# Vision transformer encoder with attention and routed expert feed-forward layers

A Trainium2 kernel in raw Bass, and a series of changes to it. Each change is traced through the code, then its result is given.

`setup` loads masks, an identity and weights by DMA and splits the weights into F16 high and low halves on ScalarE and VectorE. Each `attention` phase then walks over the images in a software pipeline: `body` issues the projection and row-maximum jobs of image `t + 1`, the scores and value products of image `t`, and the output projection and normalisation of image `t - 1`. The `ffn` phases do the same over chunks of 384 tokens. Each engine has its own instruction stream. Shared SBUF tiles and PSUM banks are ordered between engines within a phase by counting semaphores such as `job_done`, `job_read`, `k_ready`, `st_ready` and `const_ready`, the last of which announces Pool's constant memsets.

## The inputs

The reference program's inputs, by name, type and shape:

~~~text
x: float32 [64, 224, 224, 3]
L0_tok_W: float32 [192, 768]
L0_tok_b: float32 [192]
L0_tok_cls_token: float32 [1, 1, 192]
L0_tok_pos_embed: float32 [1, 197, 192]
L0_attn_W_qkv: float32 [192, 576]
L0_attn_b_qkv: float32 [576]
L0_attn_W_out: float32 [192, 192]
L0_attn_b_out: float32 [192]
L0_ffn_Wg: float32 [192, 4]
L0_ffn_bg: float32 [4]
L0_ffn_W1: float32 [4, 192, 768]
L0_ffn_b1: float32 [4, 768]
L0_ffn_W2: float32 [4, 768, 192]
L0_ffn_b2: float32 [4, 192]
L1_attn_sc_token: float32 [1, 196, 192]
L1_attn_W_qkv: float32 [192, 576]
L1_attn_W_proj: float32 [192, 192]
L1_attn_b_proj: float32 [192]
L1_ffn_w1: float32 [192, 768]
L1_ffn_b1: float32 [768]
L1_ffn_w2: float32 [768, 192]
L1_ffn_b2: float32 [192]
L1_ffn_router_w: float32 [192, 3]
L1_ffn_router_b: float32 [3]
L1_ffn_w_down: float32 [3, 192, 8]
L1_ffn_w_up: float32 [3, 8, 192]
~~~

## The kernel

This version passes the check below. Parts that the changes do not touch are left out, as marked.

~~~python
import concourse.bass as bass
from concourse import mybir
from contextlib import ExitStack
F32 = mybir.dt.float32
F16 = mybir.dt.float16
ALU = mybir.AluOpType
ACT = mybir.ActivationFunctionType
AX = mybir.AxisListType
P = 128
E = 192
EA = 128
EB = E - EA
NT = 197
NSC = 196
T1 = NT - P
HEADS, HD = 12, 16
HG = 4
NG = HEADS // HG
KD = 768 // P
NEXP = 4
CT = 3
CHUNK = CT * P
EPS = 1e-5
C_HEAD, C_HEADHI, C_HEADONE, C_LO, C_HI, C_ROW1, C_ROW01, C_N = 0, 4, 8, 12, 13, 14, 15, 16
def wait(eng, semaphore, value):
    if isinstance(value, int) and value <= 0:
        return
    eng.wait_ge(semaphore, value)
def token_tiles(n):
    return [(0, P), (P, n - P)]
def five_passes(nc, out, xh, xl, wh, wl, cols, tok, x_stationary, first=True, last=True):
    pairs = [(xh[:, 0, tok], wh[:, 0, cols]), (xl[:, tok], wh[:, 0, cols]), (xh[:, 0, tok], wl[:, 0, cols]),
             (xh[:, 1, tok], wh[:, 1, cols]), (xh[:, 1, tok], wl[:, 1, cols])]
    for n, (x, w) in enumerate(pairs):
        l, r = (x, w) if x_stationary else (w, x)
        ins = nc.tensor.matmul(out, l, r, start=first and n == 0, stop=last and n == len(pairs) - 1)
    return ins
def run_steps(eng, n, body):
# ... lines 39 to 47 left out
def setup(nc, loads_all, consts_d, masks, ident, ident16, sem, sb, sums, scratch, fill_d, tokens):
    loads = [x for x in loads_all if x[1].dtype == F16]
    stage = [sb("stage0", [P, 6144], F32), sb("stage1", [P, 6144], F32)]
    staged, hi_done, lo_done, const_done = sem("staged"), sem("hi_done"), sem("lo_done"), sem("const_done")
    padded = sem("padded")
    with nc.Block() as block:
        @block.sync
        def _(sp):
            sp.dma_start(masks[:, :], consts_d[:, 0:C_N]).then_inc(const_done, 16)
            sp.dma_start(ident[:, :], consts_d[:, C_N:C_N + P]).then_inc(const_done, 16)
            direct = [x for x in loads_all if x[1].dtype == F32]
            for src, dst, _, _, _ in direct:
                sp.dma_start(dst, src).then_inc(const_done, 16)
            sp.wait_ge(const_done, 32 + 16 * len(direct))
            pads = scratch[0].shape[0] - tokens
            for n, h in enumerate(scratch if pads else []):
                for at in range(tokens, tokens + pads, P):
                    m = min(P, tokens + pads - at)
                    sp.dma_start(h[at:at + m, :], fill_d[0:m, 0, :]).then_inc(padded, 16)
            if pads:
                sp.wait_ge(padded, 16 * len(scratch) * -(-pads // P))
            for n, (src, hi, lo, size, rows) in enumerate(loads):
                if n >= 2:
                    sp.wait_ge(lo_done, n - 1)
                sp.dma_start(stage[n % 2][0:rows, 0:size], src).then_inc(staged, 16)
                sp.wait_ge(staged, 16 * (n + 1))
        @block.scalar
        def _(act):
            act.wait_ge(const_done, 16 * (2 + len(loads_all) - len(loads)))
            nc.scalar.activation(ident16[:, :], ident[:, :], ACT.Copy)
            for n, (src, hi, lo, size, rows) in enumerate(loads):
                act.wait_ge(staged, 16 * (n + 1))
                if lo is None:
                    nc.scalar.activation(hi, stage[n % 2][0:rows, 0:size], ACT.Copy,
                                         scale=masks[:, C_ROW1:C_ROW1 + 1]).then_inc(hi_done, 1)
                else:
                    nc.scalar.activation(hi, stage[n % 2][0:rows, 0:size], ACT.Copy).then_inc(hi_done, 1)
        @block.vector
        def _(dve):
            for n, (src, hi, lo, size, rows) in enumerate(loads):
                dve.wait_ge(hi_done, n + 1)
                target = hi if lo is None else lo
                nc.vector.tensor_tensor(target, stage[n % 2][0:rows, 0:size], hi, ALU.subtract).then_inc(lo_done, 1)
            dve.wait_ge(lo_done, len(loads))
            pos, tokb, addend = sums
            nc.vector.tensor_tensor(addend[:, :, :], pos[:, :, :], tokb[:, :, :], ALU.add)
def attention(nc, layer, NB, src_d, dst_d, W, masks, ident, ident16, sem, sb, pb):
    L0 = layer == 0
# ... lines 96 to 101 left out
    NK = len(ktiles)
    SLOTS = NG * NK
    NKEYS = NT if L0 else NT + NSC
    n_ = lambda s: f"a{layer}_{s}"
    xtok = [sb(n_(f"xtok{i}"), [P, 2, 256], F32) for i in range(2)]
    xres = [sb(n_(f"xres{i}"), [P, 2, E], F32) for i in range(2)]
    xh = [sb(n_(f"xh{i}"), [P, 2, NT], F16) for i in range(2)]
    xl = [sb(n_(f"xl{i}"), [P, NT], F16) for i in range(2)]
    patches = [sb(n_(f"patch{i}"), [P, KD, NT], F32) for i in range(2)] if L0 else None
    khi = sb(n_("khi"), [P, NG, NT], F16)
    khl = sb(n_("khl"), [P, NG, NT], F16)
    k1 = [sb(n_(f"k1_{i}"), [P, NG, HG, NT], F16) for i in range(2)]
    k2 = [sb(n_(f"k2_{i}"), [P, NG, HG, NT], F16) for i in range(2)]
    q1 = [sb(n_(f"q1_{i}"), [P, NG, NT], F16) for i in range(2)]
    ql = sb(n_("ql"), [P, NG, NT], F16)
    q2 = [sb(n_(f"q2_{i}"), [P, NG, NT], F16) for i in range(2)]
    vaug = [sb(n_(f"v{i}"), [P, 2, HEADS, 32], F32) for i in range(2)]
    nmax = sb(n_("nmax"), [P, 2, NG * P], F16)
    probs = [sb(n_(f"p{i}"), [P, HG, NT], F32) for i in range(2)]
    osb = [sb(n_(f"o{i}"), [P, NG, NT], F32) for i in range(2)]
# ... lines 122 to 138 left out
    F = [pb(n_(f"F{i}"), [P, 512], F32) for i in range(3)]
    S = [pb(n_(f"S{i}"), [P, 2, NT], F32) for i in range(2)]
    O = pb(n_("O"), [P, NT], F32)
    C = [pb(n_(f"C{i}"), [P, 512], F32) for i in range(2)]
# ... lines 143 to 147 left out
    J = -(-len(jobs) // 3) * 3
    pad = J - len(jobs)
    job_at = {j: n for n, j in enumerate(jobs)}
    JS = 6
# ... lines 152 to 199 left out
    MX = len(maxes)
    def nth(t, job):
        if isinstance(t, int) and t < 0:
            return sjobs.index(job) + 1 if t == -1 and job in sjobs else 0
        return base + t * J + job_at[job] + 1
    last_q, last_tok = ("Q", NG - 1), ("h0", 1)
    def loads_until(t, i):
        half = t // 2 if isinstance(t, int) else (t - i) // 2
        return 16 * ((1 if not L0 and i == 0 else 0) + DL * (half + 1))
    def run(eng, body):
        run_steps(eng, NB, body)
    DL = 1 if L0 else 4
# ... lines 212 to 214 left out
    with nc.Block() as block:
        @block.sync
        def _(sp):
            if not L0:
                sp.dma_start(sctok[:, :, :], W["sc_d"]).then_inc(loaded[0], 16)
                sp.wait_ge(loaded[0], 16)
            def load(t, i):
                if L0:
                    src = W["xp_d"][:, bass.ds(t, 1)] if not isinstance(t, int) else W["xp_d"][:, t:t + 1]
                    sp.dma_start(patches[i][:, :, :], src.rearrange("p a k t -> p (a k) t")).then_inc(loaded[i], 16)
                else:
                    a, b = rows(src_d, t), rows1(src_d, t)
                    sp.dma_start(xtok[i][:, 0, 0:E], a).then_inc(loaded[i], 16)
                    sp.dma_start(xtok[i][:, 0, E:256], a[:, EA:E]).then_inc(loaded[i], 16)
                    sp.dma_start(xtok[i][0:T1, 1, 0:E], b).then_inc(loaded[i], 16)
                    sp.dma_start(xtok[i][0:T1, 1, E:256], b[:, EA:E]).then_inc(loaded[i], 16)
            def step(t, i, more, tail):
                j = 1 - i
                if more:
                    if L0:
                        sp.wait_ge(job_done, nth(t, last_tok))
                    else:
                        sp.wait_ge(xres_ready, t + 1)
                        sp.wait_ge(job_done, nth(t, ("xT",)))
                    load(t + 2, i)
                if tail:
                    sp.wait_ge(h_ready, 2 * t)
                    sp.dma_start(rows(dst_d, t - 1), hout[j][:, 0, :]).then_inc(stored[j], 16)
                    sp.dma_start(rows1(dst_d, t - 1), hout[j][0:T1, 1, :]).then_inc(stored[j], 16)
            load(0, 0)
            load(1, 1)
            step(0, 0, NB > 2, False)
            if NB > 4:
                with sp.Fori(0, (NB - 4) // 2) as pair:
                    step(pair * 2 + 1, 1, True, True)
                    step(pair * 2 + 2, 0, True, True)
            for t in range(max(1, NB - 3), NB + 1):
                step(t, t % 2, t + 2 < NB, True)
            for i in range(2):
                sp.wait_ge(stored[i], 32 * (NB // 2))
        @block.tensor
        def _(pe):
            def bank_of(n):
                return F[n % 3]
            pe.wait_ge(const_ready, 1)
            def front_job(job, n, t, i, count, buffers, ntok, ctx=False):
                xt, xhi, xlo = buffers
                bank = bank_of(n)
                kind = job[0]
                tiles = token_tiles(ntok)
                wait(pe, job_read, count - 2)
                img = t + cx
                if kind == "h0":
                    if job[1] == 0:
                        pe.wait_ge(loaded[i], loads_until(t, i))
                    t0, m = tiles[job[1]]
                    for k in range(KD):
                        ins = nc.tensor.matmul(bank[0:m, 0:E], patches[i][:, k, t0:t0 + m], W["wtok"][:, k, :],
                                               start=k == 0, stop=k == KD - 1)
                elif kind == "xT":
                    if L0:
                        pe.wait_ge(job_read, nth(t, last_tok))
                    elif not ctx:
                        pe.wait_ge(loaded[i], loads_until(t, i))
                    else:
                        pe.wait_ge(loaded[0], 16)
                    for f, col in ((0, 0), (EA, ntok)):
                        for tt, (t0, m) in enumerate(tiles):
                            ins = nc.tensor.transpose(bank[:, col + t0:col + t0 + m], xt[0:m, tt, f:f + P],
                                                      ident[0:m, 0:m])
                elif kind in "KQ":
                    if kind == "K" and job[1] == 0:
                        pe.wait_ge(job_read, nth(t, ("xT",)))
                    cols = kcol(job[1]) if kind == "K" else qcol(job[1])
                    ins = five_passes(nc, bank[:, 0:ntok], xhi, xlo, wh, wl, cols, slice(0, ntok), False)
                elif kind == "V":
                    for tt, (t0, m) in enumerate(tiles):
                        ins = v_passes(bank[0:m, tt * E:tt * E + E], xhi, xlo, slice(t0, t0 + m), vcol, tt)
                elif kind == "max":
                    _, tt, g, pr = job
                    t0, m = tiles[tt]
                    if tt == 0 and pr == 0:
                        pe.wait_ge(k_ready, 3 * img + g + 1)
                        pe.wait_ge(hi_ready, 7 * t + 5 + g + 4 * cx)
                    q = q1[i][:, g, t0:t0 + m]
                    if L0:
                        ins = nc.tensor.matmul(bank[0:m, 0:2 * NT].rearrange("p (h k) -> p h k", h=2), q,
                                               k1[i][:, g, 2 * pr:2 * pr + 2, :], start=True, stop=True)
                    else:
                        nc.tensor.matmul(bank[0:m, 0:NT], q, k1[i][:, g, pr, :], start=True, stop=True)
                        ins = nc.tensor.matmul(bank[0:m, NT:NKEYS], q, k1s[:, g, pr, :], start=True, stop=True)
                else:
                    pe.wait_ge(job_read, nth(t, ("max", *maxes[-1])))
                    b16 = bank[:, 0:NG * P].bitcast(F16)
                    for g in range(NG):
                        for tt, (t0, m) in enumerate(tiles):
                            ins = nc.tensor.transpose(b16[:, 2 * P * g + t0:2 * P * g + t0 + m + m % 2],
                                                      nmax[0:m + m % 2, tt, P * g:P * g + P],
                                                      ident16[0:m + m % 2, 0:m + m % 2])
                return ins
            def v_passes(out, xhi, xlo, tok, cols, tt):
                pairs = [(xhi[:, 0, tok], wh[:, 0, cols]), (xlo[:, tok], wh[:, 0, cols]),
                         (xhi[:, 0, tok], wl[:, 0, cols]), (xhi[:, 1, tok], wh[:, 1, cols]),
                         (xhi[:, 1, tok], wl[:, 1, cols])]
                for n, (l, rr) in enumerate(pairs):
                    ins = nc.tensor.matmul(out, l, rr, start=n == 0 and tt == 0, stop=n == 4,
                                           skip_group_check=True)
                return ins
            if not L0:
                for n, job in enumerate(sjobs):
                    ins = front_job(job, n, -1, 0, n, (sctok, xh[1], xl[1]), NSC, ctx=True)
                    ins.then_inc(job_done, 1 + (spad if n == len(sjobs) - 1 else 0))
            def body(t, i, front, core, tail):
                j = 1 - i
                for step in plan(front, core, tail):
                    if step[0] == "job":
                        job = step[1]
                        n = job_at[job]
                        ins = front_job(job, n, t + 1, j, base + (t + 1) * J + n, (xtok[j], xh[j], xl[j]), NT)
                        ins.then_inc(job_done, 1 + (pad if n == len(jobs) - 1 else 0))
                    elif step[0] == "scores":
                        n = step[1]
# ... lines 337 to 383 left out
        def _(act):
            def front(job, t, i, count, xhi, ntok, ctx=False):
                kind, bank = job[0], F[(job_at[job] if not ctx else sjobs.index(job)) % 3]
                if kind == "xT":
                    act.wait_ge(job_done, count + 1)
                    src = bank[:, 0:2 * ntok].rearrange("p (a t) -> p a t", a=2)
                    nc.scalar.activation(xhi[:, :, 0:ntok], src, ACT.Copy).then_inc(hi_ready, 1)
                elif kind == "K":
                    g = job[1]
                    act.wait_ge(job_done, count + 1)
                    if g == 0:
                        wait(act, job_read, nth(t - 1, ("K", NG - 1)))
                    nc.scalar.activation(khi[:, g, 0:ntok], bank[:, 0:ntok], ACT.Identity,
                                         bias=bk_lo[:, g:g + 1],
                                         scale=masks[:, C_LO:C_LO + 1]).then_inc(hi_ready, 1)
                elif kind == "Q":
                    g = job[1]
                    act.wait_ge(job_done, count + 1)
                    nc.scalar.activation(q1[i][:, g, :], bank[:, 0:NT], ACT.Identity,
                                         bias=W["bqk"][:, g:g + 1]).then_inc(hi_ready, 1)
            act.wait_ge(bias_ready, 1)
            if not L0:
                for n, job in enumerate(sjobs):
                    front(job, -1, 0, n, xh[1], NSC, ctx=True)
            def body(t, i, has_front, core, tail):
                j = 1 - i
                def copy_out(n):
                    act.wait_ge(pv_done, t * SLOTS + n + 1)
                    nc.scalar.activation(osb[i][:, n // NK, :], O[:, :], ACT.Copy).then_inc(o_ready, 1)
                for step in plan(has_front, core, tail):
                    if step[0] == "job":
                        front(step[1], t + 1, j, base + (t + 1) * J + job_at[step[1]], xh[j], NT)
                    elif step[0] == "scores":
                        n = step[1]
                        m = ktiles[n % NK][2]
                        for pr in range(2):
                            act.wait_ge(scores_done, 2 * (t * SLOTS + n) + pr + 1)
                            if pr == 0:
                                wait(act, pv_done, t * SLOTS + n - 1)
                            nc.scalar.activation(probs[n % 2][0:m, 2 * pr:2 * pr + 2, :], S[pr][0:m, :, :], ACT.Exp,
                                                 scale=scale).then_inc(probs_ready, 1)
                    elif step[0] == "pv":
                        if step[1] % NK == NK - 1:
                            copy_out(step[1])
                    elif step[1] == "oT":
                        act.wait_ge(oT_done, t)
                        src = C[0][:, 0:2 * NT].rearrange("p (a t) -> p a t", a=2)
                        wait(act, oproj_done, t - 1)
                        nc.scalar.activation(oh[:, :, :], src, ACT.Copy).then_inc(oh_ready, 1)
            run(act, body)
        @block.vector
        def _(dve):
            def front(job, t, i, count, buffers, ntok, kd, vd, ctx=False):
                xhi, xlo = buffers
                kind = job[0]
                n = job_at[job] if not ctx else sjobs.index(job)
                total, extra = (len(jobs), pad) if not ctx else (len(sjobs), spad)
                bank = F[n % 3]
                inc = 1 + (extra if n == total - 1 else 0)
# ... lines 443 to 458 left out
                elif kind == "K":
                    g = job[1]
                    dve.wait_ge(hi_ready, hbase + 2 + g)
                    wait(dve, k_ready, 3 * (img - 1) + g + 1)
                    nc.vector.scalar_tensor_tensor(khl[:, g, 0:ntok], bank[:, 0:ntok],
                                                   W["bqk"][:, NG + g:NG + g + 1], khi[:, g, 0:ntok],
                                                   ALU.add, ALU.subtract).then_inc(job_read, 1)
                elif kind == "Q":
# ... lines 467 to 485 left out
                    else:
                        src = bank[0:m, 0:NKEYS]
                        out = nmax[0:m, tt, P * g + 32 * pr + HD:P * g + 32 * pr + HD + 1]
                    with nc.allow_low_precision("a shift of the exponent, the same for all keys"):
                        nc.vector.tensor_reduce(out=out, in_=src, op=ALU.max, axis=AX.X,
                                                negate=True).then_inc(job_read, 1)
                else:
                    dve.wait_ge(job_done, count + 1)
                    dve.wait_ge(job_read, nth(t, last_q))
                    b16 = bank[:, 0:NG * P].bitcast(F16)
                    for g in range(NG):
                        ins = nc.vector.scalar_tensor_tensor(q2[i][:, g, :], ql[:, g, :], masks[:, C_HI:C_HI + 1],
                                                             b16[:, 2 * P * g:2 * P * g + NT], ALU.mult, ALU.add)
                    ins.then_inc(job_read, inc)
            nc.vector.tensor_scalar(bk_lo[:, :], W["bqk"][:, NG:2 * NG], masks[:, C_LO:C_LO + 1], None,
                                    ALU.mult).then_inc(bias_ready, 1)
            dve.wait_ge(const_ready, 1)
            if not L0:
                for n, job in enumerate(sjobs):
                    front(job, -1, 0, n, (xh[1], xl[1]), NSC, None, vs, ctx=True)
            def body(t, i, has_front, core, tail):
                j = 1 - i
                for step in plan(has_front, core, tail):
                    if step[0] == "job":
                        front(step[1], t + 1, j, base + (t + 1) * J + job_at[step[1]], (xh[j], xl[j]), NT, k1[j],
                              vaug[j])
                    elif step[0] != "tail":
                        continue
                    elif step[1] == "divide":
                        for tt, (t0, m) in enumerate(qtiles):
                            dve.wait_ge(div_done, 2 * (t - 1) + tt + 1)
                            o = C[tt][0:m, 0:NG * P].rearrange("p (h c) -> p h c", h=HEADS)
# ... lines 518 to 520 left out
                            nc.vector.tensor_tensor(otok[0:m, tt, 0:E].rearrange("p (h d) -> p h d", h=HEADS),
                                                    o[:, :, 0:HD], inv.broadcast_to([m, HEADS, HD]), ALU.mult)
                            nc.vector.tensor_tensor(otok[0:m, tt, E:256].rearrange("p (h d) -> p h d", h=HG),
                                                    o[:, EA // HD:, 0:HD],
                                                    inv[:, EA // HD:].broadcast_to([m, HG, HD]),
                                                    ALU.mult).then_inc(otok_ready, 1)
                    elif step[1] == "oT":
                        dve.wait_ge(oh_ready, t)
                        nc.vector.tensor_tensor(ol[:, :], C[0][:, 0:NT], oh[:, 0, :], ALU.subtract)
                        nc.vector.tensor_tensor(oh[EB:P, 1, :], C[0][EB:P, NT:2 * NT], oh[EB:P, 1, :],
                                                ALU.subtract).then_inc(ol_ready, 1)
                    elif step[1] == "oproj":
                        dve.wait_ge(oproj_done, t)
                        dve.wait_ge(xres_ready, t)
                        wait(dve, h_ready, 2 * (t - 1))
                        for tt, (t0, m) in enumerate(qtiles):
                            nc.vector.tensor_tensor(r[0:m, tt, :], C[1][0:m, tt * E:tt * E + E], xres[j][0:m, tt, :],
                                                    ALU.add).then_inc(r_ready, 1)
                        for tt, (t0, m) in enumerate(qtiles):
                            dve.wait_ge(r_ready, 2 * (t - 1) + tt + 1)
                            nc.vector.bn_stats(st6[0:m, tt, :], r[0:m, tt, :]).then_inc(st_ready, 1)
                        dve.wait_ge(st_ready, 6 * (t - 1) + 2)
                        nc.vector.memset(ve[:, :], 0.0)
                        for tt, (t0, m) in enumerate(qtiles):
                            nc.vector.bn_aggr(mv[0:m, tt, :], st6[0:m, tt, :]).then_inc(st_ready, 1)
                        for tt, (t0, m) in enumerate(qtiles):
                            dve.wait_ge(st_ready, 6 * (t - 1) + tt + 3)
                            nc.vector.tensor_scalar(ve[0:m, tt:tt + 1], mv[0:m, tt, 1:2], EPS, None,
                                                    ALU.add).then_inc(st_ready, 1)
                    elif step[1] == "norm":
                        dve.wait_ge(rstd_ready, 2 * t)
                        wait_stored(t, j)
                        for tt, (t0, m) in enumerate(qtiles):
                            nc.vector.tensor_scalar(hout[j][0:m, tt, :], r[0:m, tt, :], mv[0:m, tt, 0:1],
                                                    rstd[0:m, tt:tt + 1], ALU.subtract, ALU.mult).then_inc(h_ready, 1)
            def wait_stored(t, j):
                if isinstance(t, int):
                    wait(dve, stored[j], 32 * ((t - 1 - j) // 2))
                else:
                    dve.wait_ge(stored[j], (t - 1 - j) * 16)
            run(dve, body)
        @block.gpsimd
        def _(pool):
            pool.memset(nmax[:, :, :], 0.0)
            for v in vaug + ([] if L0 else [vs]):
                pool.memset(v[:, :, :, HD + 1:32], 0.0)
                pool.memset(v[:, :, :, HD:HD + 1], 1.0)
            pool.memset(mhalf[:, :], -0.5).then_inc(const_ready, 1)
            pool.wait_ge(const_ready, 1)
            def mask_keys(g, t, kd1, kd2, ntok):
                pool.wait_ge(job_read, nth(t, ("K", g)))
                for h in range(HG):
                    pool.tensor_tensor(kd1[:, g, h, 0:ntok], khl[:, g, 0:ntok],
                                       masks[:, C_HEAD + h:C_HEAD + h + 1].broadcast_to([P, ntok]), ALU.mult)
                    ins = pool.tensor_scalar(kd2[:, g, h, 0:ntok], khl[:, g, 0:ntok],
                                             masks[:, C_HEADHI + h:C_HEADHI + h + 1],
                                             masks[:, C_HEADONE + h:C_HEADONE + h + 1], ALU.mult, ALU.add)
                ins.then_inc(k_ready, 1)
            if not L0:
                for g in range(NG):
                    mask_keys(g, -1, k1s, k2s, NSC)
            def body(t, i, has_front, core, tail):
                j = 1 - i
                for step in plan(has_front, core, tail):
                    if step[0] == "job" and step[1][0] == "K":
                        mask_keys(step[1][1], t + 1, k1[j], k2[j], NT)
                    elif step[0] == "job" and step[1][0] == "nmaxT":
                        if L0:
                            pool.wait_ge(job_read, nth(t + 1, last_tok))
                        else:
                            pool.wait_ge(loaded[j], loads_until(t + 1, j))
                        wait(pool, r_ready, 2 * t)
                        for tt, (t0, m) in enumerate(qtiles):
                            ins = pool.tensor_tensor(xres[j][0:m, tt, :], xtok[j][0:m, tt, 0:E], W["bo"][0:m, :],
                                                     ALU.add)
                        ins.then_inc(xres_ready, 1)
                    elif step == ("tail", "oproj"):
                        for tt, (t0, m) in enumerate(qtiles):
                            pool.wait_ge(st_ready, 6 * (t - 1) + tt + 5)
                            wait(pool, h_ready, 2 * (t - 1))
                            pool.tensor_tensor(rstd[0:m, tt:tt + 1], ve[0:m, tt:tt + 1], mhalf[0:m, tt:tt + 1],
                                               ALU.pow).then_inc(rstd_ready, 1)
            run(pool, body)
def ffn(nc, layer, NC, src_d, dst_d, W, masks, ident, sem, sb, pb):
    L0 = layer == 0
    NE = NEXP if L0 else 1
    SL = NE * KD
    LAG = 2
    GC = 4 if L0 else 32
    NR = 3
    n_ = lambda s: f"f{layer}_{s}"
    w1h, w1l, w2h, w2l = W["w1h"], W["w1l"], W["w2h"], W["w2l"]
    xtok = [sb(n_(f"xtok{i}"), [P, CT, 256], F32) for i in range(2)]
    xh = [sb(n_(f"xh{i}"), [P, 2, CHUNK], F16) for i in range(2)]
    xl = [sb(n_(f"xl{i}"), [P, CHUNK], F16) for i in range(2)]
    hid = [sb(n_(f"hid{i}"), [P, CHUNK], F32) for i in range(2)]
# ... lines 617 to 642 left out
    U = [pb(n_(f"U{i}"), [P, CHUNK], F32) for i in range(2)]
    Y = [pb(n_(f"Y{i}"), [P, E], F32) for i in range(CT)]
    X = [pb(n_(f"X{i}"), [P, CHUNK], F32) for i in range(2)]
    G = pb(n_("G"), [P, CHUNK], F32)
# ... lines 647 to 667 left out
    GS = 7 if L0 else 19
    NS = 2 * CT + 1
    FRONT = 3
    LOWT = 4
    def loads_until(t, i):
        half = t // 2 if isinstance(t, int) else (t - i) // 2
        return 32 * (half + 1)
    def tok_view(d, t):
        s = slice(t * CHUNK, t * CHUNK + CHUNK) if isinstance(t, int) else bass.ds(t * CHUNK, CHUNK)
        return d[s, :].rearrange("(c p) f -> p c f", c=CT)
    def run(eng, body):
        run_steps(eng, NC, body)
    def carried(t, n, core, tail):
        if n >= LAG:
            return (t, n - LAG) if core else None
        return (t - 1, SL - LAG + n) if tail else None
    with nc.Block() as block:
        @block.sync
        def _(sp):
            def body(t, i, front, core, tail):
                j = 1 - i
                if front:
                    wait(sp, y_read, CT * NE * t)
                    v = tok_view(src_d, t + 1)
                    sp.dma_start(xtok[j][:, :, 0:E], v).then_inc(loaded[j], 16)
                    sp.dma_start(xtok[j][:, :, E:256], v[:, :, EA:E]).then_inc(loaded[j], 16)
                if tail:
                    sp.wait_ge(h_ready, CT * t)
                    sp.dma_start(tok_view(dst_d, t - 1), hout[j][:, :, :]).then_inc(stored[j], 16)
            run(sp, body)
            for i in range(2):
                sp.wait_ge(stored[i], 16 * ((NC + 1 - i) // 2))
        @block.tensor
        def _(pe):
            pe.wait_ge(const_ready, 1)
            def up(t, i, n):
                wait(pe, gelu_done, t * SL + n - 1)
                if n == 0:
                    pe.wait_ge(xl_ready, 2 * t + 2)
                five_passes(nc, U[n % 2][:, :], xh[i], xl[i], w1h, w1l, slice(n * P, n * P + P),
                            slice(0, CHUNK), False).then_inc(up_done, 1)
# ... lines 709 to 729 left out
            def transposes(t, i):
                pe.wait_ge(loaded[i], loads_until(t, i))
                for a in range(2):
                    wait(pe, xl_ready, 2 * (t - 1) + a + 1)
                    for c in range(CT):
                        ins = nc.tensor.transpose(X[a][:, c * P:c * P + P], xtok[i][:, c, a * EA:a * EA + P],
                                                  ident[:, :])
                    ins.then_inc(xT_done, 1)
# ... lines 738 to 756 left out
            def v5(out, i, tok, c):
                pairs = [(xh[i][:, 0, tok], W["wgh"][:, 0, :]), (xl[i][:, tok], W["wgh"][:, 0, :]),
                         (xh[i][:, 0, tok], W["wgl"][:, 0, :]), (xh[i][:, 1, tok], W["wgh"][:, 1, :]),
                         (xh[i][:, 1, tok], W["wgl"][:, 1, :])]
                for m, (l, r) in enumerate(pairs):
                    ins = nc.tensor.matmul(out, l, r, start=m == 0 and c == 0, stop=m == 4, skip_group_check=True)
                return ins
            transposes(0, 0)
            def shifted(t, i, front, core, tail):
                if not isinstance(t, int) or t >= 0:
                    body(t, i, front, core, tail)
            run(pe, shifted)
        @block.scalar
        def _(act):
            def split(t, i):
                for a in range(2):
                    act.wait_ge(xT_done, 2 * t + a + 1)
                    nc.scalar.activation(xh[i][:, a, :], X[a][:, :], ACT.Copy).then_inc(xh_ready, 1)
            def body(t, i, front, core, tail):
                j = 1 - i
                if core:
                    for n in range(SL):
                        act.wait_ge(up_done, t * SL + n + 1)
                        wait(act, hl_ready, t * SL + n - 1)
                        nc.scalar.activation(hid[n % 2][:, :], U[n % 2][:, :], ACT.Gelu,
                                             bias=W["b1"][:, n:n + 1]).then_inc(gelu_done, 1)
                        act.wait_ge(gelu_done, t * SL + n + 1)
                        act_free(t, n)
                        nc.scalar.activation(hh[n % 3][:, :], hid[n % 2][:, :], ACT.Copy).then_inc(hh_ready, 1)
                        if n == 0 and not L0:
                            act.wait_ge(gate_done, t + 1)
                            g = G[:, 0:CT * GC].rearrange("p (c k) -> p c k", c=CT)
                            wait(act, gate_step, GS * t)
                            nc.scalar.activation(low[:, :, :], g[:, :, 8:32], ACT.Gelu).then_inc(low_ready, 1)
                        if n == FRONT and front:
                            split(t + 1, j)
                        if n == LOWT and not L0:
                            act.wait_ge(lowT_done, t + 1)
                            nc.scalar.activation(lowT[i][:, :], G[0:32, :], ACT.Copy).then_inc(lowT_ready, 1)
            def act_free(t, n):
                m = t * SL + n - 3
                if isinstance(m, int) and m < 0:
                    return
                k = (n - 3) % KD
                e_before = (n - 3) // KD
                if k == KD - 1:
                    act.wait_ge(y_done, CT * (t * NE + e_before + 1))
                else:
                    act.wait_ge(down_done, (t * NE + e_before) * (KD - 1) + k + 1)
            split(0, 0)
            def shifted(t, i, front, core, tail):
                if not isinstance(t, int) or t >= 0:
                    body(t, i, front, core, tail)
            run(act, shifted)
        @block.vector
        def _(dve):
# ... lines 813 to 822 left out
                def then(ins):
                    s[0] += 1
                    ins.then_inc(gate_step, 1)
                    dve.wait_ge(gate_step, GS * t + s[0])
# ... lines 827 to 855 left out
            def body(t, i, front, core, tail):
                j = 1 - i
                for n in range(SL if core else LAG + 3):
# ... lines 859 to 871 left out
                    if tail and n == LAG + 2:
                        dve.wait_ge(rstd_ready, t)
                        wait_stored(t, j)
                        for c in range(CT):
                            nc.vector.tensor_scalar(hout[j][:, c, :], acc[:, c, :], mv[:, c, 0:1], rstd[:, c:c + 1],
                                                    ALU.subtract, ALU.mult).then_inc(h_ready, 1)
            def gate_all(t, i):
                k = gate(t, i)
# ... lines 880 to 882 left out
                def then(ins):
                    s[0] += 1
                    ins.then_inc(gate_step, 1)
                    dve.wait_ge(gate_step, GS * t + s[0])
                then(nc.vector.tensor_scalar(den[:, :], den[:, :], 1e-6, None, ALU.add))
                then(nc.vector.reciprocal(den[:, :], den[:, :]))
                then(nc.vector.tensor_tensor(comb[:, :, :], pr[:, :, :],
                                             den[:, :].unsqueeze(2).broadcast_to([P, CT, NR]), ALU.mult))
                then(nc.vector.tensor_tensor(lowc[:, :, 8:32].rearrange("p c (e r) -> p c e r", e=NR),
                                             low[:, :, :].rearrange("p c (e r) -> p c e r", e=NR),
                                             comb[:, :, :].unsqueeze(3).broadcast_to([P, CT, NR, 8]), ALU.mult))
                assert s[0] == GS, s[0]
            def combine(t, i, e):
                if e == 0:
                    wait(dve, h_ready, CT * t)
                for c in range(CT):
                    g = CT * (t * NE + e) + c
                    dve.wait_ge(y_done, g + 1)
                    if not L0:
                        nc.vector.tensor_tensor(acc[:, c, :], Y[c][:, :], xtok[i][:, c, 0:E], ALU.add).then_inc(y_read, 1)
                        continue
                    if e:
                        dve.wait_ge(y_read, g - CT + 1)
                    prev = acc[:, c, :] if e else xtok[i][:, c, 0:E]
                    nc.vector.scalar_tensor_tensor(acc[:, c, :], Y[c][:, :], chosen[i][:, c, e:e + 1], prev,
                                                   ALU.mult, ALU.add).then_inc(y_read, 1)
            def stats(t):
                for c in range(CT):
                    dve.wait_ge(y_read, CT * (t * NE + NE - 1) + c + 1)
                    nc.vector.bn_stats(st6[:, c, :], acc[:, c, :]).then_inc(st_ready, 1)
                dve.wait_ge(st_ready, NS * t + CT)
                nc.vector.memset(ve[:, :], 0.0)
                for c in range(CT):
                    nc.vector.bn_aggr(mv[:, c, :], st6[:, c, :]).then_inc(st_ready, 1)
                dve.wait_ge(st_ready, NS * t + 2 * CT)
                nc.vector.tensor_scalar(ve[:, :], mv[:, :, 1], EPS, None, ALU.add).then_inc(st_ready, 1)
            def wait_stored(t, j):
                if isinstance(t, int):
                    wait(dve, stored[j], 16 * ((t - 1 - j) // 2))
                else:
                    dve.wait_ge(stored[j], (t - 1 - j) * 8)
            dve.wait_ge(const_ready, 1)
            split(0, 0)
            def shifted(t, i, front, core, tail):
                if not isinstance(t, int) or t >= 0:
                    body(t, i, front, core, tail)
            run(dve, shifted)
        @block.gpsimd
        def _(pool):
            pool.memset(mhalf[:, :], -0.5)
            if L0:
                pool.memset(seen[:, :, 0:1], 0.0)
            else:
                pool.memset(base_e[:, :, :], 2.718281828459045)
                pool.memset(lowc[:, :, 0:8], 0.0)
                pool.memset(eq[:, :, NR:NR + 1], 0.0)
            pool.tensor_scalar(ones2[:, :], ident[:, :], 0.0, masks[:, C_ROW01:C_ROW01 + 1], ALU.mult,
                               ALU.add).then_inc(const_ready, 1)
            def body(t, i, front, core, tail):
                if core and not L0:
                    pool.wait_ge(gate_step, GS * t + 3)
                    pool.tensor_tensor(pr[:, :, :], base_e[:, :, :], lg[:, :, 0:NR], ALU.pow).then_inc(gate_step, 1)
                if tail:
                    pool.wait_ge(st_ready, NS * t)
                    pool.tensor_tensor(rstd[:, :], ve[:, :], mhalf[:, :], ALU.pow).then_inc(rstd_ready, 1)
            def shifted(t, i, front, core, tail):
                if not isinstance(t, int) or t >= 0:
                    body(t, i, front, core, tail)
            run(pool, shifted)
def vit_tower(nc, NB, a, out):
    NC = -(-NB * NT // CHUNK)
    TOK = NC * CHUNK
    scratch = [nc.dram_tensor(f"h{n}", (TOK, E), F32, kind="Internal").ap() for n in range(3)]
    flat = lambda t: t[:, :].rearrange("p a -> p a") if len(t.shape) == 2 else t[:, :, :].rearrange("p a b -> p (a b)")
    with ExitStack() as whole:
        keep = lambda name, shape, dt: whole.enter_context(nc.sbuf_tensor("sb_" + name, shape, dt))
        masks, ident, ident16 = keep("masks", [P, C_N], F32), keep("ident", [P, P], F32), keep("ident16", [P, P], F16)
        loads = []
        def halves(name, src, shape, rows=P):
            hi, lo = keep(name + "_hi", shape, F16), keep(name + "_lo", shape, F16)
            size = 1
            for s in shape[1:]:
                size *= s
            loads.append((flat(src), flat(hi), flat(lo), size, rows))
            return hi, lo
        def single(name, src, shape):
            t = keep(name, shape, F32)
            size = 1
            for s in shape[1:]:
                size *= s
            loads.append((flat(src), flat(t), None, size, shape[0]))
            return t
        def two_rows(name, src, shape):
            t = keep(name, shape, F16)
            loads.append((flat(src), flat(t), None, shape[1] * shape[2], P))
            return t
# ... lines 979 to 1003 left out
        def phase(f, *args):
            with ExitStack() as own:
                sb = lambda name, shape, dt: own.enter_context(nc.sbuf_tensor(name, shape, dt))
                pb = lambda name, shape, dt: own.enter_context(nc.psum_tensor(name, shape, dt))
                sem = lambda name: own.enter_context(nc.semaphore(name))
                f(sem, sb, pb, *args)
# ... lines 1010 to 1015 left out
def lay_out(inputs, np):
    f = {k: np.asarray(v) for k, v in inputs.items()}
    NB = f["x"].shape[0]
# ... lines 1019 to 1030 left out
    def two_tiles(w):
        return np.stack([w[:EA], np.concatenate([w[EA:], w[EA:]])], 1)
    def heads_twice(w):
        w = w.reshape(*w.shape[:-1], HEADS, 1, HD)
        return np.concatenate([w, w], -2).reshape(*w.shape[:-3], HEADS * 2 * HD)
# ... lines 1036 to 1050 left out
    def two_rows(b):
        out = np.zeros((P, *b.shape), np.float32)
        out[0], out[1] = b, b
        return out
# ... lines 1055 to 1080 left out
def kernel(**inputs):
# ... lines 1082 to 1086 left out
    NB = _np.asarray(inputs["x"]).shape[0]
    tokens = -(-NB * NT // CHUNK) * CHUNK
    nc = _bacc.Bacc("TRN2", target_bir_lowering=False, num_devices=1)
    args = {k: nc.dram_tensor(k, v.shape, _mybir.dt.from_np(v.dtype), kind="ExternalInput").ap()
            for k, v in arrays.items()}
    out = nc.dram_tensor("out", (tokens, E), F32, kind="ExternalOutput").ap()
# ... lines 1093 to 1096 left out
~~~

## The check

Each version is built for the chip and then run in the instruction-level simulator with its race detector on. The run must end, and the outputs must be finite and agree with the reference within bounds. A version can fail by a data race (a PSUM bank conflict among them), a semaphore race, a deadlock, NaN or inf, wrong values, a read of memory that it has not written, or a refusal by the build. The simulator fills memory that was never written with NaN and refuses most reads of bytes that still belong to an earlier tile.

## Change 1, to the kernel above

~~~diff
--- before.py
+++ after.py
@@ -256,7 +256,6 @@
         def _(pe):
             def bank_of(n):
                 return F[n % 3]
-            pe.wait_ge(const_ready, 1)
             def front_job(job, n, t, i, count, buffers, ntok, ctx=False):
                 xt, xhi, xlo = buffers
                 bank = bank_of(n)
~~~

The change removes TensorE's wait on `const_ready` at the start of its block in `attention`. Two things are to be checked: whether the Pool memsets of columns `HD` to 32 in `vaug` and `vs` are complete before TensorE's first matmul on them, and whether the Pool memset of `nmax` is complete before the transposes of the `nmaxT` job read it.

Pool issues the memsets of `nmax`, `vaug` and `vs`, then `pool.memset(mhalf[:, :], -0.5).then_inc(const_ready, 1)`, then its own `pool.wait_ge(const_ready, 1)`. The Trainium skill (GPSIMD Engine Reference) has each core go through instructions in order, and an instruction completes when all eight cores are done. `const_ready` at 1 therefore covers every earlier memset. `mask_keys` runs behind that wait and raises `k_ready`. A group's first `max` job on TensorE runs `pe.wait_ge(k_ready, 3 * img + g + 1)`, a count of 1 or more. `body` issues jobs for `t + 1` and scores for `t`, so image 0's `max` waits precede the first matmul on `vaug` or `vs`.

The `nmaxT` transposes read `nmax[0:m + m % 2, ...]`: with `m` = 69 that is 70 rows, one more than `tensor_reduce` writes. They stand behind `pe.wait_ge(job_read, nth(t, ("max", *maxes[-1])))`. VectorE raises that count, and it ran `dve.wait_ge(const_ready, 1)` before its first `front`. The chain is memset, `const_ready`, reduce, `job_read`, transpose, so both reads stay ordered.

Verdict: it passes the check.

Result: the version passed the check.

## Change 2, to the kernel above

~~~diff
--- before.py
+++ after.py
@@ -73,11 +73,11 @@
                 sp.wait_ge(staged, 16 * (n + 1))
         @block.scalar
         def _(act):
-            act.wait_ge(const_done, 16 * (2 + len(loads_all) - len(loads)))
+            act.wait_ge(const_done, 32)
             nc.scalar.activation(ident16[:, :], ident[:, :], ACT.Copy)
             for n, (src, hi, lo, size, rows) in enumerate(loads):
                 act.wait_ge(staged, 16 * (n + 1))
-                if lo is None:
+                if lo is None and hi.dtype == F16:
                     nc.scalar.activation(hi, stage[n % 2][0:rows, 0:size], ACT.Copy,
                                          scale=masks[:, C_ROW1:C_ROW1 + 1]).then_inc(hi_done, 1)
                 else:
~~~

In `setup` ScalarE now waits for 32 on `const_done`, whatever the number of direct loads, and the scaled branch also requires `hi` to be F16. Two things are to be checked: whether `const_done` at 32 implies that the DMA into `ident` has landed before `ident16` is computed, and whether every load without a `lo` still takes the branch scaled by `C_ROW1`.

SP raises `const_done` by 16 for the DMA into `masks`, by 16 for the one into `ident`, and by 16 for each load in `direct`, which `single` supplies with its F32 destinations. SP issues all of these without a wait between them; `sp.wait_ge(const_done, 32 + 16 * len(direct))` comes after the last. The Trainium skill (DMA: Bandwidth & Descriptors) states that completion is not FIFO per issuing engine and that DMAs in flight on one semaphore can fill each other's count.

So 32 can be made of increments from direct loads while `ident` is still in flight. ScalarE's next instruction, `nc.scalar.activation(ident16[:, :], ident[:, :], ACT.Copy)`, can then read bytes that have not landed. The later reads of `masks` are safe: they follow `staged`, whose DMAs SP issues after the full count.

`loads` keeps only entries with `x[1].dtype == F16`, and `hi` is that `x[1]`. The added `hi.dtype == F16` is therefore always true and the branch is unchanged. The wait at 32 is a semaphore race, and one that a chip can lose.

Verdict: it fails with a semaphore race.

Result: the version failed with a semaphore race.

~~~text
SemaphoreRace: Activation (I-104) waits for semaphore $103 const_done >= 32, which can be met by SP (I-52) (incremented it to 16), SP (I-53) (incremented it to 32) and also by SP (I-57) (incremented it to 96), SP (I-58) (incremented it to 112): on hardware the wait may pass after either.
~~~

## Change 3, to the kernel above

~~~diff
--- before.py
+++ after.py
@@ -539,9 +539,9 @@
                         for tt, (t0, m) in enumerate(qtiles):
                             dve.wait_ge(r_ready, 2 * (t - 1) + tt + 1)
                             nc.vector.bn_stats(st6[0:m, tt, :], r[0:m, tt, :]).then_inc(st_ready, 1)
-                        dve.wait_ge(st_ready, 6 * (t - 1) + 2)
-                        nc.vector.memset(ve[:, :], 0.0)
                         for tt, (t0, m) in enumerate(qtiles):
+                            dve.wait_ge(st_ready, 6 * (t - 1) + tt + 1)
+                            dve.wait_ge(const_ready, 1)
                             nc.vector.bn_aggr(mv[0:m, tt, :], st6[0:m, tt, :]).then_inc(st_ready, 1)
                         for tt, (t0, m) in enumerate(qtiles):
                             dve.wait_ge(st_ready, 6 * (t - 1) + tt + 3)
@@ -569,9 +569,10 @@
             pool.wait_ge(const_ready, 1)
             def mask_keys(g, t, kd1, kd2, ntok):
                 pool.wait_ge(job_read, nth(t, ("K", g)))
+                pool.wait_ge(const_ready, 1)
                 for h in range(HG):
-                    pool.tensor_tensor(kd1[:, g, h, 0:ntok], khl[:, g, 0:ntok],
-                                       masks[:, C_HEAD + h:C_HEAD + h + 1].broadcast_to([P, ntok]), ALU.mult)
+                    pool.tensor_scalar(kd1[:, g, h, 0:ntok], khl[:, g, 0:ntok],
+                                       masks[:, C_HEAD + h:C_HEAD + h + 1], None, ALU.mult)
                     ins = pool.tensor_scalar(kd2[:, g, h, 0:ntok], khl[:, g, 0:ntok],
                                              masks[:, C_HEADHI + h:C_HEADHI + h + 1],
                                              masks[:, C_HEADONE + h:C_HEADONE + h + 1], ALU.mult, ALU.add)
@@ -910,9 +911,9 @@
                 for c in range(CT):
                     dve.wait_ge(y_read, CT * (t * NE + NE - 1) + c + 1)
                     nc.vector.bn_stats(st6[:, c, :], acc[:, c, :]).then_inc(st_ready, 1)
-                dve.wait_ge(st_ready, NS * t + CT)
-                nc.vector.memset(ve[:, :], 0.0)
                 for c in range(CT):
+                    dve.wait_ge(st_ready, NS * t + c + 1)
+                    dve.wait_ge(const_ready, 1)
                     nc.vector.bn_aggr(mv[:, c, :], st6[:, c, :]).then_inc(st_ready, 1)
                 dve.wait_ge(st_ready, NS * t + 2 * CT)
                 nc.vector.tensor_scalar(ve[:, :], mv[:, :, 1], EPS, None, ALU.add).then_inc(st_ready, 1)
~~~

The change drops the memsets of `ve` in `attention` and `ffn`, makes each `bn_aggr` wait for its own `st_ready` count, adds waits on `const_ready`, and computes `kd1` with `tensor_scalar`. Two things are to be checked: whether each `st_ready` count implies that the `st6` slice read by that `bn_aggr` is written, and whether every element of `ve` that Pool reads has been written.

In `attention` each image adds six to `st_ready`, in stream order two `bn_stats`, two `bn_aggr`, two `tensor_scalar`. `bn_stats` number `tt` brings the count to `6 * (t - 1) + tt + 1`, the value its `bn_aggr` waits for. In `ffn`, `NS` is 7: three `bn_stats`, three `bn_aggr`, one `tensor_scalar`. The wait for `NS * t + c + 1` is met by the `bn_stats` of slice `c`. All increments come from VectorE, whose queue is strict FIFO, so each `st6` slice is written before it is read.

In `attention` the `tensor_scalar` writes `ve[0:m, tt:tt + 1]`, and Pool reads that same slice after `6 * (t - 1) + tt + 5`, the count this write raises. In `ffn` one `tensor_scalar` writes all of `ve[:, :]` as the seventh increment, and Pool waits for `NS * t`. No element needs the memset.

The added waits ask for `const_ready` at 1, which VectorE and Pool have already seen earlier in their streams. `kd1` is still `khl` times the same `C_HEAD` column, ahead of the `kd2` instruction that raises `k_ready`.

Verdict: it passes the check.

Result: the version passed the check.

## Change 4, to the kernel above

~~~diff
--- before.py
+++ after.py
@@ -401,7 +401,7 @@
                     act.wait_ge(job_done, count + 1)
                     nc.scalar.activation(q1[i][:, g, :], bank[:, 0:NT], ACT.Identity,
                                          bias=W["bqk"][:, g:g + 1]).then_inc(hi_ready, 1)
-            act.wait_ge(bias_ready, 1)
+            act.wait_ge(const_ready, 1)
             if not L0:
                 for n, job in enumerate(sjobs):
                     front(job, -1, 0, n, xh[1], NSC, ctx=True)
~~~

In `attention` ScalarE's opening wait is now for `const_ready` at 1, where it was for `bias_ready` at 1. Two things are to be checked: whether the VectorE write of `bk_lo` is ordered before ScalarE's first `K` activation reads it as bias, and whether Pool's increment of `const_ready` comes without depending on any ScalarE work behind that wait.

VectorE writes `bk_lo` ahead of `dve.wait_ge(const_ready, 1)` and of every `front` call. ScalarE reads it as `bias=bk_lo[:, g:g + 1]` in a `K` job, behind `act.wait_ge(job_done, count + 1)`. TensorE raises that count, and for group 0 its `K` job first runs through `pe.wait_ge(job_read, nth(t, ("xT",)))`. `job_read` is the count that VectorE's `front` raises job by job, and `nth` gives at least 1 for the first `xT`. The Trainium skill (PSUM page) states that VectorE's queue is strict FIFO and that updates attached to an engine instruction fire on its completion. The chain is `bk_lo`, a later VectorE job, `job_read`, TensorE's `K` job, `job_done`, ScalarE's read, so it holds without `bias_ready`.

Pool's stream begins with the memsets of `nmax` and `vaug` (and `vs`), then `pool.memset(mhalf[:, :], -0.5).then_inc(const_ready, 1)`. Its first wait comes after that instruction. The increment depends on nothing from ScalarE, and one increment meets a wait at 1. No circle closes, and `bias_ready` may rise to 1 unread.

Verdict: it passes the check.

Result: the version passed the check.

## Change 5, on top of change 3

~~~diff
--- before.py
+++ after.py
@@ -401,7 +401,7 @@
                     act.wait_ge(job_done, count + 1)
                     nc.scalar.activation(q1[i][:, g, :], bank[:, 0:NT], ACT.Identity,
                                          bias=W["bqk"][:, g:g + 1]).then_inc(hi_ready, 1)
-            act.wait_ge(bias_ready, 1)
+            act.wait_ge(const_ready, 1)
             if not L0:
                 for n, job in enumerate(sjobs):
                     front(job, -1, 0, n, xh[1], NSC, ctx=True)
@@ -541,7 +541,6 @@
                             nc.vector.bn_stats(st6[0:m, tt, :], r[0:m, tt, :]).then_inc(st_ready, 1)
                         for tt, (t0, m) in enumerate(qtiles):
                             dve.wait_ge(st_ready, 6 * (t - 1) + tt + 1)
-                            dve.wait_ge(const_ready, 1)
                             nc.vector.bn_aggr(mv[0:m, tt, :], st6[0:m, tt, :]).then_inc(st_ready, 1)
                         for tt, (t0, m) in enumerate(qtiles):
                             dve.wait_ge(st_ready, 6 * (t - 1) + tt + 3)
@@ -569,7 +568,6 @@
             pool.wait_ge(const_ready, 1)
             def mask_keys(g, t, kd1, kd2, ntok):
                 pool.wait_ge(job_read, nth(t, ("K", g)))
-                pool.wait_ge(const_ready, 1)
                 for h in range(HG):
                     pool.tensor_scalar(kd1[:, g, h, 0:ntok], khl[:, g, 0:ntok],
                                        masks[:, C_HEAD + h:C_HEAD + h + 1], None, ALU.mult)
@@ -913,7 +911,6 @@
                     nc.vector.bn_stats(st6[:, c, :], acc[:, c, :]).then_inc(st_ready, 1)
                 for c in range(CT):
                     dve.wait_ge(st_ready, NS * t + c + 1)
-                    dve.wait_ge(const_ready, 1)
                     nc.vector.bn_aggr(mv[:, c, :], st6[:, c, :]).then_inc(st_ready, 1)
                 dve.wait_ge(st_ready, NS * t + 2 * CT)
                 nc.vector.tensor_scalar(ve[:, :], mv[:, :, 1], EPS, None, ALU.add).then_inc(st_ready, 1)
~~~

ScalarE's opening wait in `attention` moves from `bias_ready` to `const_ready`, and the waits on `const_ready` before each `bn_aggr` and inside `mask_keys` are removed. Two things are to be checked: whether the remaining waits order each `bn_aggr` and `mask_keys` call after the writes it reads, and whether VectorE's write of `bk_lo` is ordered before ScalarE's first `K` activation.

Each `bn_aggr` in `attention` keeps its wait for `6 * (t - 1) + tt + 1`, the count that its own `bn_stats` raises. In `ffn` it keeps `NS * t + c + 1`, with `NS` = 7 and three `bn_stats` first. `mask_keys` reads `khl` and `masks`: it keeps `pool.wait_ge(job_read, nth(t, ("K", g)))`, which VectorE's write of `khl[:, g, 0:ntok]` meets, and `masks` was loaded in `setup`. The removed waits asked for `const_ready` at 1. VectorE runs that wait before its `body` in both phases, and Pool in `attention` runs it ahead of every `mask_keys` call, so the version it starts from only repeated it.

`bk_lo` is written ahead of all VectorE `front` calls on a strict FIFO queue. TensorE's `K` job for group 0 waits for `job_read` at `nth(t, ("xT",))`, 1 or more, a count that VectorE's `front` raises. ScalarE reads `bk_lo` only after that job's `job_done`. Its opening wait at 1 is met by Pool's `mhalf` memset, which has no wait ahead of it. The bias is written before the read, and nothing waits in a circle.

Verdict: it passes the check.

Result: the version passed the check.
